# A change to a kernel

A Trainium2 kernel in raw Bass. Each change is traced through the code before it is run; then its result is given, and at the end why.

## The inputs

From the reference program:

~~~python
kernel_name = 'mk_xattn_seq_d2_seqx_r8_dc13a5'
~~~

The reference program's inputs, by name, type and shape:

~~~text
x: float32 [32, 56, 128]
ctx_1024: float32 [32, 1500, 128]
mask_BxS_bf0: bool [32, 56]
L0_xattn_sa_wqkv: float32 [128, 384]
L0_xattn_sa_wproj: float32 [128, 128]
L0_xattn_sa_bproj: float32 [128]
L0_xattn_ed_wkv: float32 [128, 256]
L0_xattn_ed_wq: float32 [128, 128]
L0_xattn_ed_wproj: float32 [128, 128]
L0_xattn_ed_bproj: float32 [128]
L0_xattn_ff_w1: float32 [128, 512]
L0_xattn_ff_b1: float32 [512]
L0_xattn_ff_w2: float32 [512, 128]
L0_xattn_ff_b2: float32 [128]
L0_xattn_ln1_g: float32 [128]
L0_xattn_ln1_b: float32 [128]
L0_xattn_ln2_g: float32 [128]
L0_xattn_ln2_b: float32 [128]
L0_xattn_ln3_g: float32 [128]
L0_xattn_ln3_b: float32 [128]
L1_xattn_attn_norm_w: float32 [128]
L1_xattn_to_qkv_w: float32 [128, 3072]
L1_xattn_to_out_w: float32 [1024, 128]
L1_xattn_persist_mem: float32 [16, 16, 64]
L1_xattn_mem_pool_norm_w: float32 [128]
L1_xattn_to_mem_tokens_w: float32 [128, 128]
L1_xattn_ff_norm_w: float32 [128]
L1_xattn_ff_w1: float32 [128, 682]
L1_xattn_ff_b1: float32 [682]
L1_xattn_ff_w2: float32 [341, 128]
L1_xattn_ff_b2: float32 [128]
~~~

## The kernel

This version passes the check below. Parts that the changes do not touch are left out, as marked.

~~~python
from contextlib import ExitStack
import numpy as np
import concourse.bass as bass
from concourse import mybir
F32 = mybir.dt.float32
F16 = mybir.dt.float16
BF16 = mybir.dt.bfloat16
I32 = mybir.dt.int32
ALU = mybir.AluOpType
ACT = mybir.ActivationFunctionType
AX = mybir.AxisListType
B, T, C = 32, 56, 128
J = 1500
H0, D0 = 16, 8
H1, D1 = 16, 64
NPAIR = B // 2
TP = 64
# ... lines 18 to 21 left out
U = 4
DFF, DFFP = 341, 384
PREFIX, NM = 32, 16
NK1 = T + 1 + PREFIX - NM
EPS0, EPS1 = 1e-5, 1.1920929e-07
def constants():
    p = np.arange(128)
    ident = np.eye(128, dtype=np.float32)
# ... lines 30 to 36 left out
    causal1 = np.zeros((128, NK1), np.float32)
# ... lines 38 to 48 left out
def program(nc, dram):
    ctx = ExitStack()
    with ctx:
        def sb(name, shape, dt=F32):
            return ctx.enter_context(nc.sbuf_tensor(name + "_sb", shape, dt))
        def sem(name):
            return ctx.enter_context(nc.semaphore(name))
        ps_a = ctx.enter_context(nc.psum_tensor("ps_a", [128, 1024], F32))
        ps_b = ctx.enter_context(nc.psum_tensor("ps_b", [128, 1024], F32))
        ps_c = ctx.enter_context(nc.psum_tensor("ps_c", [128, 1024], F32))
        ps_d = ctx.enter_context(nc.psum_tensor("ps_d", [128, 1024], F32))
        banks = [(ps_a, ps_b, ps_c, ps_d)[n // 2][:, 512 * (n % 2):512 * (n % 2) + 512] for n in range(8)]
        const = sb("const", [128, CONST_WIDTH])
        at = 0
        ident = const[:, at:at + 128]; at += 128
# ... lines 64 to 67 left out
        causal1 = const[:, at:at + NK1]; at += NK1
# ... lines 69 to 72 left out
        x_all = sb("x_all", [128, NPAIR, C])
        on_all = sb("on_all", [128, B, TP])
        pool_all = sb("pool_all", [128, B])
        NJ = H1 // 2
        w_qk1 = sb("w_qk1", [128, 2, 1024])
        w_v1 = sb("w_v1", [128, 1024])
        w_out1 = sb("w_out1", [128, NJ, C])
        w_mem = sb("w_mem", [128, C])
        w_up1 = sb("w_up1", [128, 6, 128])
        w_down1 = sb("w_down1", [128, 3, C])
        cols1 = sb("cols1", [128, 3 + 6])
        row_b1 = sb("row_b1", [128, C])
        persist_k = sb("persist_k", [128, NJ, NM])
        loaded1 = sem("loaded1")
        n_loads1 = 16 * 9
        early = ExitStack()
        def sbe(name, shape, dt=F32):
            return early.enter_context(nc.sbuf_tensor(name + "_sb", shape, dt))
# ... lines 91 to 96 left out
        rstd = sbe("rstd", [128, NPAIR])
# ... lines 98 to 106 left out
        def sbm(name, shape, dt=F32):
            return self_only.enter_context(nc.sbuf_tensor(name + "_sb", shape, dt))
# ... lines 109 to 115 left out
        context_in = [sem(f"cross_context_in{r}") for r in range(3)]
        def load_context(sp, b, r):
            sp.dma_start(context[r][:], dram["ctx"][b].rearrange("(p k) c -> p k c", k=KT)).then_inc(context_in[r], 16)
        loaded = sem("loaded")
        steps_counted = sem("steps_counted")
# ... lines 121 to 129 left out
        def rsqrt(ve, link, y, v, tmp, eps):
            link(nc.vector.tensor_scalar(v, v, eps, None, ALU.add))
            rsqrt_guess(link, y, v)
            for _ in range(3):
                rsqrt_step(link, y, v, tmp)
        def chain(eng, semaphore, base, per):
            count = [0]
            def link(ins):
                count[0] += 1
                ins.then_inc(semaphore, 1)
                eng.wait_ge(semaphore, base + count[0])
# ... lines 141 to 144 left out
        x_clear, x_loaded = sem("x_clear"), sem("x_loaded")
# ... lines 146 to 151 left out
        Q = {n: context_in if n == "context_in" else [sem(f"cross_{n}{r}") for r in range(3)] if n.endswith("_in") else sem("cross_" + n) for n in per}
        ln_chain, sum_chain, cleared = sem("ln_chain"), sem("sum_chain"), sem("cleared")
        NLN = 9
        A = {n: sem("rows_" + n) for n in ("z_ready", "zt_done", "xn3_ready", "xn1_ready", "z2_ready", "z2t_done",
                                           "xq_ready", "q2_done", "q_high", "q_high_out", "q_low", "q_low_out", "scales_ready")}
        ln_rows = sem("ln_rows")
        NLINKS_SELF = 17 + 2 + 2 + 11
        queries_in = [sem(f"cross_queries_in{r}") for r in range(2)]
        def context_sums(pool, b, r):
            link, ends = chain(pool, sum_chain, b * 3, 3)
            rows = context[r]
# ... lines 163 to 168 left out
        def context_normed(r, first=0, end=KT):
# ... lines 170 to 175 left out
        def context_deviation(pool, b):
            link, ends = chain(pool, ln_chain, b * NLN, NLN)
            mu, var, tmp, rstd = ln[:, 0, :], ln[:, 1, :], ln[:, 3, :], ln[:, 4, :]
# ... lines 179 to 187 left out
            nc.gpsimd.tensor_tensor(ln[:, 5, :], mu, rstd, ALU.mult).then_inc(Q["stats_ready"], 1)
            ends()
        with self_only, ExitStack() as p1:
            def sb1(name, shape, dt=F32):
                return p1.enter_context(nc.sbuf_tensor(name + "_sb", shape, dt))
# ... lines 193 to 206 left out
            NIT = NPAIR // U
# ... lines 208 to 211 left out
            S = {n: sem("self_" + n) for n in names}
            dve1 = sem("dve1")
# ... lines 214 to 218 left out
            with nc.Block() as block:
# ... lines 220 to 253 left out
                def _(pe):
# ... lines 255 to 272 left out
                    pe.wait_ge(A["xn1_ready"], NIT)
# ... lines 274 to 280 left out
                    def scores0(i, u):
# ... lines 282 to 290 left out
                        for b2 in range(2):
                            for half in range(2):
                                rows = slice(64 * half, 64 * half + 64)
# ... lines 294 to 362 left out
                def _(act):
# ... lines 364 to 368 left out
                    def keys_out(i):
                        act.wait_ge(S["k_done"], i + 1)
                        nc.scalar.copy(k0[:], banks[5]).then_inc(S["k0_ready"], 1)
                    def queries_out(i):
                        act.wait_ge(S["q_done"], i + 1)
                        nc.scalar.mul(q0[:], banks[4], float(C) ** -0.5).then_inc(S["q0_ready"], 1)
                    for i in range(NIT):
# ... lines 376 to 385 left out
                        for step in range(U + 2):
# ... lines 387 to 393 left out
                            for part in range(2) if u >= 0 else []:
# ... lines 395 to 397 left out
                                nc.scalar.copy(e0_t[u % 2][:, 4 * part:4 * part + 4, :],
                                               banks[3 + 4 * part].rearrange("p (c t) -> p c t", c=4)).then_inc(S["et_ready"], 1)
# ... lines 400 to 402 left out
                        nc.scalar.copy(o0_t[:], banks[1]).then_inc(S["o0t_ready"], 1)
# ... lines 404 to 406 left out
                def _(pool):
                    nc.gpsimd.memset(x_all[:], 0.0).then_inc(x_clear, 1)
# ... lines 409 to 445 left out
                def _(ve):
# ... lines 447 to 463 left out
                    for q in range(NIT):
                        ve.wait_ge(A["xn3_ready"], q + 1)
                        nc.vector.tensor_scalar(xn[:, q, 0, :], banks[q], cols[:, 0:1], cols[:, 1:2], ALU.mult,
                                                ALU.add).then_inc(A["xn1_ready"], 1)
# ... lines 468 to 481 left out
                    def rows_counted(first, end):
                        for n in range(first, end):
                            ins = nc.vector.bn_stats(stats[:, n, :], r1[:, n, :])
                        row_link(ins)
                        for n in range(first, end):
                            ins = nc.vector.bn_aggr(meanvar[:, n, :], stats[:, n, :])
                        row_link(ins)
                    for i in range(NIT):
# ... lines 490 to 511 left out
                        for u in range(U):
# ... lines 513 to 516 left out
                            if u == 1:
                                wait("v_done")
                                nc.vector.tensor_tensor(v_wide[:].rearrange("p n c h d -> p (n c) h d"),
                                                        ps_d[:, :].rearrange("p (n h d) -> p n h d", h=2, d=D0),
                                                        own_half.unsqueeze(1).unsqueeze(3).broadcast_to([128, 16 * U, 2, D0]),
                                                        ALU.mult).then_inc(S["v_ready"], 1)
# ... lines 523 to 540 left out
                        nc.vector.tensor_tensor(o0[:].rearrange("p (n d) -> p n d", d=D0),
                                                banks[0].rearrange("p (n d) -> p n d", d=D0),
                                                s_sum[:].rearrange("p u h -> p (u h)").unsqueeze(2).broadcast_to([128, U * H0, D0]),
                                                ALU.mult).then_inc(S["o0_ready"], 1)
# ... lines 545 to 547 left out
        with ExitStack() as p2:
            def sb2(name, shape, dt=F32):
                return p2.enter_context(nc.sbuf_tensor(name + "_sb", shape, dt))
# ... lines 551 to 577 left out
            keys_filled = [sem(f"keys_filled{r}") for r in range(3)]
            NG = NPAIR // U
            first_queries = sem("first_queries")
# ... lines 581 to 588 left out
            o_chain = sem("o_chain")
            m_chain = sem("m_chain")
# ... lines 591 to 623 left out
            with nc.Block() as block:
# ... lines 625 to 655 left out
                def _(sp):
                    def fill_keys(r):
                        sp.dma_start(keys[r][3:128:PARTS, :, 0:J], dram["ones"]).then_inc(keys_filled[r], 16)
# ... lines 659 to 706 left out
                def _(pe):
# ... lines 708 to 726 left out
                    def emit(b, r, has):
# ... lines 728 to 739 left out
                        def rows_turn(q):
                            pe.wait_ge(A["z2_ready"], q + 1)
                            if q > 0:
                                pe.wait_ge(A["q_low"], q)
                            for u in range(U):
                                last = nc.tensor.transpose(ps_d[:, 128 * u:128 * u + 128], z2[:, U * q + u, :], ident)
                            last.then_inc(A["z2t_done"], 1)
# ... lines 747 to 767 left out
                        for s in range(KT):
# ... lines 769 to 832 left out
                            if has(-1) and s == O_BACK:
                                wait("o_rows_ready", -1, 1)
                                alone(pe)
                                nc.tensor.transpose(misc[:, 0:T], o_rows[:], ident[0:T, 0:T]).then_inc(Q["o_rows_t_done"], 1)
                            if has(1) and s == NEG:
# ... lines 838 to 842 left out
                                nc.tensor.transpose(misc[0:8, 0:2 * T], neg_max[:], ident[0:2 * T, 0:2 * T]).then_inc(Q["neg_t_done"], 1)
# ... lines 844 to 852 left out
                def _(act):
# ... lines 854 to 857 left out
                    def rows_turned(q):
                        act.wait_ge(A["z2t_done"], q + 1)
                        nc.scalar.activation(xq[:, q, :], ps_d[:, 0:512], ACT.Identity, bias=cols[:, 3:4],
                                             scale=cols[:, 2:3]).then_inc(A["xq_ready"], 1)
                    def rows_normed(q):
                        for n in range(U * q, U * q + U):
                            ins = nc.scalar.activation(z2[:, n, :], r1[:, n, :], ACT.Identity, bias=newton[:, n:n + 1],
                                                       scale=rstd[:, n:n + 1])
                        ins.then_inc(A["z2_ready"], 1)
# ... lines 867 to 872 left out
                    def queries_high(q):
                        act.wait_ge(A["q2_done"], q + 1)
                        nc.scalar.mul(q_half(q, 0), ps_d[:, 0:512], float(C) ** -0.5).then_inc(A["q_high"], 1)
# ... lines 876 to 880 left out
                    def emit(b, r, has):
# ... lines 882 to 887 left out
                        for s in range(KT):
# ... lines 889 to 898 left out
                            if s > 0 and has(0):
                                wait("scores_done", 0, s + 1)
                                wait("pv_done", 0, s - 1)
                                nc.scalar.activation(probs[s % 2][:].rearrange("p (e n) -> p e n", e=2),
                                                     halves(ps_a[:, :]), ACT.Exp).then_inc(Q["probs_ready"], 1)
# ... lines 904 to 906 left out
                            if has(4) and s == SUM:
                                wait("pool_done", 4, 1)
                                nc.scalar.copy(pool_all[:, b + 4:b + 5], misc[:, 0:1]).then_inc(Q["pooled"], 1)
                            if s == 0 and has(0):
                                wait("scores_done", 0, s + 1)
                                wait("pv_done", 0, s - 1)
                                nc.scalar.activation(probs[s % 2][:].rearrange("p (e n) -> p e n", e=2),
                                                     halves(ps_a[:, :]), ACT.Exp).then_inc(Q["probs_ready"], 1)
# ... lines 915 to 930 left out
                def _(ve):
                    nc.vector.memset(xs_t[:, J:JP], 0.0).then_inc(cleared, 1)
                    row_link, _ = chain(ve, ln_rows, NLINKS_SELF, 0)
                    def rows_normed(q):
                        for n in range(U * q, U * q + U):
                            ins = nc.vector.tensor_scalar(z2[:, n, :], r1[:, n, :], meanvar[:, n, 0:1], rstd[:, n:n + 1],
                                                          ALU.subtract, ALU.mult)
                        ins.then_inc(A["z2_ready"], 1)
                    def queries_low(q):
                        ve.wait_ge(A["q_high"], q + 1)
                        nc.vector.scalar_tensor_tensor(q_half(q, 1), ps_d[:, 0:512], float(C) ** -0.5, q_half(q, 0),
                                                       ALU.mult, ALU.subtract).then_inc(A["q_low"], 1)
# ... lines 943 to 953 left out
                    def clear(first, end):
                        for r in range(first, end):
# ... lines 956 to 959 left out
                            nc.vector.memset(keys[r][:, :, J:JP], 0.0).then_inc(cleared, 1)
                    def emit(b, r, has):
# ... lines 962 to 969 left out
                        for s in range(KT):
# ... lines 971 to 982 left out
                            if has(-1) and s == O_ROWS:
# ... lines 984 to 987 left out
                                rows = o_rows[:].rearrange("p (e q h d) -> p e q h d", e=2, q=4, h=2)
# ... lines 989 to 1016 left out
        with ExitStack() as p3:
            def sb3(name, shape, dt=F32):
                return p3.enter_context(nc.sbuf_tensor(name + "_sb", shape, dt))
            NB = 2 * U
            NIT = NPAIR // U
            NKM = T + 1
            SC = 4 * NK1
            half_gate_b = sb3("half_gate_b", [128, 3])
            ident16 = sb3("ident16", [128, 128], BF16)
            causal16 = sb3("causal16", [128, 4, NK1], BF16)
            mem_rows = sb3("mem_rows", [B, C])
            mem_cols = sb3("mem_cols", [128, B])
            mem_t = sb3("mem_t", [128, B])
            mem_k = sb3("mem_k", [128, NJ, B])
            st_all = sb3("st_all", [128, NPAIR + 1, 6])
            mv_all = sb3("mv_all", [128, NPAIR + 1, 2])
            ms_all = sb3("ms_all", [128, 3, NPAIR + 1])
            xm = sb3("xm", [128, B, TP])
            half_one = sb3("half_one", [128, 1])
            st1 = sb3("st1", [128, U, 6])
            mv1 = sb3("mv1", [128, U, 2])
            ms1 = sb3("ms1", [128, 3, U])
            h = sb3("h", [128, U, C])
            normed = sb3("normed", [128, U, C])
            NTURN = 4
# ... lines 1042 to 1051 stand in the diff
            o1_t = [sb3(f"o1_t{n}", [128, NJ, 128]) for n in range(U)]
            h_t = sb3("h_t", [128, U * 128])
            gate_e = sb3("gate_e", [128, 3, U * 128])
            y = sb3("y", [128, U, C])
            per3 = dict(turn_done=16, turn_read=16, sines=16, rotated=16, v_done=NB, v_ready=NB, s_done=2 * U,
# ... lines 1057 to 1059 left out
            names = ["h_ready", "hn_ready", "ht_done", "ht_ready", "down_done", "y_ready", *per3]
            R = {n: sem("segment_" + n) for n in names}
            stored = sem("stored")
            loaded_v = sem("loaded_v")
            persist_ready = sem("persist_ready")
# ... lines 1065 to 1070 stand in the diff
            WEIGHTED = {2: ((0, 0),), 3: ((0, 1),), 5: ((1, 0),), 6: ((1, 1),), 8: ((2, 0),), 9: ((2, 1),), 11: ((3, 0), (3, 1))}
# ... lines 1072 to 1077 stand in the diff
                    if not isinstance(value, int) or value > 0:
                        eng.wait_ge(R[n], value)
                return wait
            def up_banks(i, m):
                return (banks[2 * m], banks[2 * m + 1]) if i == NIT - 1 else (banks[6], banks[7])
            def slice_of(n):
                return n // 4 % 2, n % 4 + 4 * (n // 8)
            def scores1(u):
                return (ps_a, ps_b)[u % 2][:, :].rearrange("p (r n) -> p r n", r=2)[:, :, 0:SC].rearrange(
                    "p r (j k) -> p r j k", j=4)
            def s1_view(u, half):
                return s1[u][:, 8 * half:8 * half + 8, :].rearrange("p (r j) k -> p r j k", r=2)
            def top1(u, half):
                return s1_max[:, u, 8 * half:8 * half + 8].rearrange("p (r j) -> p r j", r=2)
            with nc.Block() as block:
                @block.sync
                def _(sp):
                    for b2 in range(NB):
                        sp.dma_start(v1[NKM:NK1, b2, :], dram["persist_v"]).then_inc(loaded_v, 16)
                    sp.wait_ge(loaded_v, 16 * NB)
                    sp.sem_inc(stored, 1)
                    for i in range(NIT):
                        sp.wait_ge(R["y_ready"], i + 1)
                        for b2 in range(2):
                            sp.dma_start(dram["out"].rearrange("(i u b) t c -> i b t u c", b=2, u=U)[i, b2],
                                         y[64 * b2:64 * b2 + T, :, :]).then_inc(stored, 16)
                    sp.wait_ge(stored, 32 * NIT + 1)
                @block.gpsimd
                def _(pool):
# ... lines 1107 to 1113 stand in the diff
                        for n in range(16):
                            wait("turn_read", n + 1)
                            kind, j = slice_of(n)
                            dst = k1[:, j, :, 0:T] if kind else q1[:, j, :].rearrange("p (b t) -> p b t", t=TP)[:, :, 0:T]
                            a, b = turn_a[n % NTURN], turn_b[n % NTURN]
                            nc.gpsimd.tensor_tensor(b[:], b[:], sin[:, 0:T].unsqueeze(1).broadcast_to([128, NB, T]), ALU.mult
                                                    ).then_inc(R["sines"], 1)
                            wait("sines", n + 1)
                            nc.gpsimd.tensor_tensor(dst, a[:], b[:], ALU.add).then_inc(R["rotated"], 1)
                    def softmax(i):
                        wait = waiter3(pool, i)
                        def normalise(u):
                            wait("sum_ready", u + 1)
                            nc.gpsimd.tensor_tensor(s1[u][:], s1[u][:],
                                                    s1_sum[:, u, :].unsqueeze(2).broadcast_to([128, 16, NK1]),
                                                    ALU.mult).then_inc(R["e_normal"], 1)
                        for u in range(U):
# ... lines 1131 to 1134 left out
                            nc.gpsimd.tensor_tensor(s1_view(u, 1), s1_view(u, 1),
                                                    top1(u, 1).unsqueeze(3).broadcast_to([128, 2, 4, NK1]),
# ... lines 1137 to 1139 left out
                    rotate(0)
                    for i in range(NIT):
                        softmax(i)
                        if i + 1 < NIT:
# ... lines 1144 to 1150 stand in the diff
                            last = nc.tensor.matmul(banks[4 + q][:, 128 * u:128 * u + 128],
# ... lines 1152 to 1181 stand in the diff
                    def values1(i, u, half):
                        wait = waiter3(pe, i)
                        if u > 0:
                            wait("v_ready", 2 * u + half - 1)
                        else:
                            wait("o_ready", 2 * U, -1)
                        rows = xm[:, NB * i + 2 * u:NB * i + 2 * u + 2, :].rearrange("p b t -> p (b t)")
                        nc.tensor.matmul(banks[4 + half], rows, w_v1[:, 512 * half:512 * half + 512], start=True, stop=True
                                         ).then_inc(R["v_done"], 1)
# ... lines 1191 to 1261 left out
                    def mlp_up(i, m):
# ... lines 1263 to 1265 left out
                        elif i < NIT - 1:
# ... lines 1267 to 1271 left out
                    def mlp_down(i):
                        wait = waiter3(pe, i)
                        wait("up_ready", 3)
                        for u in range(U):
                            for m in range(3):
                                last = nc.tensor.matmul(banks[6][:, 128 * u:128 * u + 128], gate_e[:, m, 128 * u:128 * u + 128],
                                                        w_down1[:, m, :], start=(m == 0), stop=(m == 2))
                        last.then_inc(R["down_done"], 1)
                    def mlp(i, n):
                        if n == HT_AT:
                            mlp_turned(i)
                        if n in UP_AT:
# ... lines 1284 to 1293 stand in the diff
                        wait = waiter3(pe, i)
                        for half in range(2):
                            wait("rotated", 8 + 8 * half)
                            for u in range(U):
                                scores(i, half, u)
                                if i > 0 and half == 0:
                                    values1(i, u // 2, u % 2)
                        for n in range(16):
                            for u in OUT.get(n, ()) if i > 0 else ():
                                out(i - 1, u)
                            if i + 1 < NIT:
                                projected(i + 1, n)
                            late = LATE_VALUES.get(n, ()) if i > 0 else ()
                            for u, half in late[:1]:
                                values1(i, u, half)
                            for u, part in TURNED.get(n, ()):
                                turned(i, u, part)
                            for u, half in late[1:]:
                                values1(i, u, half)
                            for u, half in WEIGHTED.get(n, ()):
                                weighted(i, u, half)
                            if i > 0:
                                mlp(i - 1, n + EARLIER * (i == NIT - 1))
                    for u in range(U):
                        out(NIT - 1, u)
                    for n in range(16):
                        mlp(NIT - 1, n)
# ... lines 1321 to 1333 stand in the diff
                        for b2 in range(2):
                            ins = nc.scalar.copy(v1[0:NKM, 2 * u + b2, 512 * half:512 * half + 512],
                                                 banks[4 + half][64 * b2:64 * b2 + NKM, :])
                        ins.then_inc(R["v_ready"], 1)
                    def exp1(i, u):
# ... lines 1339 to 1341 left out
                        nc.scalar.activation(s1[u][:], s1[u][:], ACT.Exp, scale=float(D1) ** -0.5).then_inc(R["e_ready"], 1)
                    def turned(i, u, part):
# ... lines 1344 to 1347 left out
                        nc.scalar.copy(e1_t[u % 2][:, 4 * part:4 * part + 4, :],
                                       banks[2 + part % 2][0:NK1, :].rearrange("p (n t) -> p n t", n=4)).then_inc(R["et_ready"], 1)
                    def weighted(i, u, half):
# ... lines 1351 to 1353 left out
                        nc.scalar.copy(o1_t[u][:, 4 * half:4 * half + 4, :],
                                       banks[4 + half].rearrange("p (n t) -> p n t", n=4)).then_inc(R["o_ready"], 1)
                    def mlp(i, n):
                        wait = waiter3(act, i)
                        if n == HT_AT:
                            wait("ht_done")
                            nc.scalar.activation(h_t[:], banks[6], ACT.Identity, scale=cols1[:, 2:3]).then_inc(R["ht_ready"], 1)
                        if n in UP_AT:
                            m = UP_AT.index(n)
                            wait("up_done", m + 1)
                            nc.scalar.activation(gate_e[:, m, :], up_banks(i, m)[1], ACT.Tanh,
                                                 bias=half_gate_b[:, m:m + 1], scale=0.5).then_inc(R["gate_tanh"], 1)
# ... lines 1366 to 1373 stand in the diff
                            values1(i, u // 2, u % 2)
                        for u in range(U + 1):
                            if u < U:
                                wait("s_top", u + 1)
# ... lines 1378 to 1380 left out
                        for n in range(16):
                            late = LATE_VALUES.get(n, ()) if i > 0 else ()
                            for u, half in late[:1]:
                                values1(i, u, half)
                            for u, part in TURNED.get(n, ()):
                                turned(i, u, part)
                            for u, half in late[1:]:
                                values1(i, u, half)
                            for u, half in WEIGHTED.get(n, ()):
                                weighted(i, u, half)
                            if i > 0:
                                mlp(i - 1, n + EARLIER * (i == NIT - 1))
                    for n in range(16):
                        mlp(NIT - 1, n)
# ... lines 1395 to 1440 stand in the diff
                        wait = waiter3(ve, i)
                        link = tail[i][0]
                        ms, rstd, tmp = ms1[:, 0, :], ms1[:, 1, :], ms1[:, 2, :]
                        if n == NORM_AT[0]:
                            wait("out_done", U)
                            nc.vector.tensor_tensor(h[:], banks[7].rearrange("p (u c) -> p u c", u=U),
                                                    x_all[:, U * i:U * i + U, :], ALU.add).then_inc(R["h_ready"], 1)
                            wait("h_ready")
                            for u in range(U):
                                ins = nc.vector.bn_stats(st1[:, u, :], h[:, u, :])
                            link(ins)
                        if n == NORM_AT[1]:
                            for u in range(U):
                                ins = nc.vector.bn_aggr(mv1[:, u, :], st1[:, u, :])
                            link(ins)
                            link(nc.vector.tensor_tensor(ms, mv1[:, :, 0], mv1[:, :, 0], ALU.mult))
                            link(nc.vector.tensor_tensor(ms, ms, mv1[:, :, 1], ALU.add))
                        if n == NORM_AT[2]:
                            rsqrt(ve, link, rstd, ms, tmp, EPS1)
                        if n == NORM_AT[3]:
                            for u in range(U):
                                ins = nc.vector.tensor_scalar(normed[:, u, :], h[:, u, :], ms1[:, 1, u:u + 1], None, ALU.mult)
                            ins.then_inc(R["hn_ready"], 1)
                    def mlp(i, n):
                        wait = waiter3(ve, i)
                        link, ends = tail[i]
                        if n - 1 in UP_AT:
# ... lines 1468 to 1472 left out
                            nc.vector.scalar_tensor_tensor(g, up, cols1[:, 3 + m:4 + m], g, ALU.add,
                                                           ALU.mult).then_inc(R["up_ready"], 1)
# ... lines 1475 to 1484 left out
                    def memory_keys(i):
                        main[i][0](nc.vector.tensor_copy(k1[:, :, :, T:NKM], mem_k[:, :, NB * i:NB * i + NB].unsqueeze(3)))
# ... lines 1487 to 1496 left out
                    def softmax(i):
                        wait = waiter3(ve, i)
                        link, ends = main[i]
                        def total(u):
                            wait("e_ready", u + 1)
                            link(nc.vector.reduce_sum(s1_sum[:, u, :], s1[u][:], AX.X))
                            link(nc.vector.scalar_tensor_tensor(s1_sum[:, u, :], s1[u][:, :, T], float(NM - 1), s1_sum[:, u, :],
                                                                ALU.mult, ALU.add))
                            nc.vector.reciprocal(s1_sum[:, u, :], s1_sum[:, u, :]).then_inc(R["sum_ready"], 1)
                        for u in range(U):
                            wait("s_done", u + 1)
                            link(nc.vector.reduce_max(top1(u, 0), scores1(u), AX.X))
                            nc.vector.tensor_tensor(s1_view(u, 0), scores1(u),
                                                    top1(u, 0).unsqueeze(3).broadcast_to([128, 2, 4, NK1]),
                                                    ALU.subtract).then_inc(R["s_read"], 1)
                        for u in range(U):
                            wait("s_done", U + u + 1)
                            nc.vector.reduce_max(top1(u, 1), scores1(u), AX.X).then_inc(R["s_top"], 1)
                            if u >= 2:
                                total(u - 2)
# ... lines 1517 to 1525 stand in the diff
                            memory_keys(i + 1)
                        for n in range(16):
                            if i + 1 < NIT:
                                rotate(i + 1, n)
                            if i > 0:
                                mlp_normed(i - 1, n + EARLIER * (i == NIT - 1))
                                mlp(i - 1, n + EARLIER * (i == NIT - 1))
                    for n in range(16):
                        mlp_normed(NIT - 1, n)
                        mlp(NIT - 1, n)
# ... lines 1536 to 1539 left out
INPUTS = {
    "x": ("x", lambda a: a),
    "ctx": ("ctx_1024", lambda a: a),
    "mask": ("mask_BxS_bf0", lambda a: as_words(a).reshape(1, B, T)),
# ... lines 1544 to 1598 left out
~~~

## The check

Each version is built for the chip and then run in the instruction-level simulator with its race detector on. The run must end, and the outputs must be finite and agree with the reference within bounds. A version can fail by a data race, a semaphore race, a deadlock, NaN or inf, wrong values, a read of memory that it has not written, or a refusal by the build. The simulator fills memory that was never written with NaN and refuses most reads of bytes that still belong to an earlier tile.

## Change 1, to the kernel above

~~~diff
--- before.py
+++ after.py
@@ -1042,10 +1042,11 @@
             turn_a = [sb3(f"turn_a{n}", [128, NB, T]) for n in range(NTURN)]
             turn_b = [sb3(f"turn_b{n}", [128, NB, T]) for n in range(NTURN)]
             q1 = sb3("q1", [128, NJ, U * 128])
-            normed_all = q1[:, 0:4, :].rearrange("p q (u c) -> p (q u) c", u=U)
             k1 = sb3("k1", [128, NJ, NB, NK1])
             v1 = sb3("v1", [NK1, NB, 1024])
             s1 = [sb3(f"s1_{u}", [128, 16, NK1]) for u in range(U)]
+            normed_all = [s1[q // 2][:].rearrange("p h k -> p (h k)")[:, 512 * (q % 2):512 * (q % 2) + 512].rearrange(
+                "p (u c) -> p u c", u=U) for q in range(NIT)]
             s1_max = sb3("s1_max", [128, U, 16])
             s1_sum = sb3("s1_sum", [128, U, 16])
             e1_t = [sb3(f"e1_t{n}", [NK1, 16, 128]) for n in range(2)]
@@ -1065,6 +1066,7 @@
             tail_chain, main_chain = sem("tail_chain"), sem("main_chain")
             mem_pe, mem_dve = sem("mem_pe"), sem("mem_dve")
             head_pe, head_act, head_dve = sem("head_pe"), sem("head_act"), sem("head_dve")
+            head_x, head_turned = sem("head_x"), sem("head_turned")
             NTAIL, NMAIN = 2 + 2 + 11 + 3 + 1, 1 + U + 2 * U
             TURNED = {0: ((0, 0), (0, 1)), 1: ((0, 2), (0, 3)), 2: ((1, 0), (1, 1)), 3: ((1, 2), (1, 3)), 5: ((2, 0), (2, 1)),
                       6: ((2, 2), (2, 3)), 8: ((3, 0), (3, 1)), 9: ((3, 2), (3, 3))}
@@ -1072,6 +1074,13 @@
             NORM_AT, HT_AT, UP_AT, DOWN_AT, OUT = (2, 3, 4, 5), 7, (8, 10, 12), 14, {0: (0, 1), 1: (2, 3)}
             LATE_VALUES = {0: ((2, 0), (2, 1)), 1: ((3, 0), (3, 1))}
             ROW_AT, Y_AT, EARLIER = 6, 15, 2
+            FIRST_VALUES = {n: (n - 6) for n in range(6, 14)}
+            FIRST_TURNS = {11: 1, 12: 2, 13: 3}
+            MEM = U
+            def stat_of(pair):
+                return pair if pair < U else pair + 1
+            def turn_bank(q):
+                return banks[(4, 6, 7, 6)[q]]
             def waiter3(eng, i):
                 def wait(n, k=1, d=0):
                     value = (i + d) * per3.get(n, 1) + k
@@ -1107,7 +1116,6 @@
                     pool.wait_ge(loaded1, n_loads1)
                     nc.gpsimd.tensor_copy(k1[:, :, :, NKM:NK1], persist_k[:].unsqueeze(2).broadcast_to([128, NJ, NB, NM])
                                           ).then_inc(persist_ready, 1)
-                    pool.wait_ge(head_pe, 8)
                     nc.gpsimd.memset(q1[:].rearrange("p j (b t) -> p (j b) t", t=TP)[:, :, T:TP], 0.0).then_inc(persist_ready, 1)
                     def rotate(i):
                         wait = waiter3(pool, i)
@@ -1144,7 +1152,7 @@
                             rotate(i + 1)
                 @block.tensor
                 def _(pe):
-                    nc.tensor.transpose(ps_a[0:B, 0:128], pool_all[:], ident).then_inc(mem_pe, 1)
+                    nc.tensor.transpose(ps_b[0:B, 0:128], pool_all[:], ident).then_inc(mem_pe, 1)
                     for q in range(4):
                         for u in range(U):
                             pair = U * q + u
@@ -1152,30 +1160,36 @@
                                                     on_all[:, 2 * pair:2 * pair + 2, :].rearrange("p b t -> p (b t)"),
                                                     w_projx[:], start=True, stop=True)
                         last.then_inc(head_pe, 1)
-                    pe.wait_ge(mem_dve, 1)
-                    nc.tensor.transpose(ps_a[:, 512:512 + B], mem_rows[:], ident[0:B, 0:B]).then_inc(mem_pe, 1)
-                    pe.wait_ge(mem_dve, 2)
-                    pe.wait_ge(loaded1, n_loads1)
-                    nc.tensor.matmul(ps_b[:, 0:B], w_mem[:], mem_cols[:], start=True, stop=True).then_inc(mem_pe, 1)
-                    for q in range(4):
+                    def rows_turn(q):
                         pe.wait_ge(head_dve, q + 1)
+                        if q > 0:
+                            pe.wait_ge(head_x, 4)
+                        if q == 3:
+                            pe.wait_ge(head_act, 2)
                         for u in range(U):
-                            last = nc.tensor.transpose(banks[4 + q][:, 128 * u:128 * u + 128], normed_all[:, U * q + u, :], ident)
-                        last.then_inc(head_pe, 1)
-                    pe.wait_ge(mem_dve, 3)
-                    pe.wait_ge(loaded1, n_loads1)
-                    for j in range(NJ):
-                        last = nc.tensor.matmul(ps_b[:, 512 + B * j:512 + B * j + B], w_qk1[:, 1, 128 * j:128 * j + 128],
-                                                mem_t[:], start=True, stop=True)
-                    last.then_inc(mem_pe, 1)
-                    pe.wait_ge(mem_dve, 5)
-                    pe.wait_ge(head_act, 4)
+                            last = nc.tensor.transpose(turn_bank(q)[:, 128 * u:128 * u + 128], normed_all[q][:, u, :], ident)
+                        last.then_inc(head_turned, 1)
+                    def memory(n):
+                        if n == 0:
+                            pe.wait_ge(mem_dve, 1)
+                            nc.tensor.transpose(ps_b[:, 128:128 + B], mem_rows[:], ident[0:B, 0:B]).then_inc(mem_pe, 1)
+                        if n == 1:
+                            pe.wait_ge(mem_dve, 2)
+                            nc.tensor.matmul(ps_b[:, 192:192 + B], w_mem[:], mem_cols[:], start=True, stop=True).then_inc(mem_pe, 1)
+                        if n == 3:
+                            pe.wait_ge(mem_dve, 3)
+                            for j in range(NJ):
+                                last = nc.tensor.matmul(ps_b[:, 512 + B * j:512 + B * j + B], w_qk1[:, 1, 128 * j:128 * j + 128],
+                                                        mem_t[:], start=True, stop=True)
+                            last.then_inc(mem_pe, 1)
                     def projected(i, n):
                         wait = waiter3(pe, i)
                         if n >= 2:
                             wait("turn_read", n - 1)
                         elif i > 0:
                             wait("s_copied", 3, -1)
+                        if n == 0:
+                            pe.wait_ge(head_act, i + 1)
                         kind, j = slice_of(n)
                         nc.tensor.matmul(banks[n % 2][:, 0:NB * T], w_qk1[:, kind, 128 * j:128 * j + 128],
                                          xm[:, NB * i:NB * i + NB, 0:T], start=True, stop=True).then_inc(R["turn_done"], 1)
@@ -1284,10 +1298,18 @@
                             mlp_up(i, UP_AT.index(n))
                         if n == DOWN_AT:
                             mlp_down(i)
+                    pe.wait_ge(loaded1, n_loads1)
+                    rows_turn(0)
                     for n in range(16):
                         projected(0, n)
-                        if n % 2 == 1:
-                            values1(0, n // 4, n // 2 % 2)
+                        memory(n)
+                        if n in FIRST_VALUES:
+                            if n == 6:
+                                pe.wait_ge(mem_dve, 4)
+                                pe.wait_ge(head_x, 4)
+                            values1(0, FIRST_VALUES[n] // 2, FIRST_VALUES[n] % 2)
+                        if n in FIRST_TURNS:
+                            rows_turn(FIRST_TURNS[n])
                     pe.wait_ge(persist_ready, 2)
                     pe.wait_ge(loaded_v, 16 * NB)
                     for i in range(NIT):
@@ -1321,13 +1343,12 @@
                 @block.scalar
                 def _(act):
                     act.wait_ge(loaded1, n_loads1)
-                    for q in range(4):
-                        act.wait_ge(head_pe, 4 + q + 1)
+                    def rows_turned(q):
+                        act.wait_ge(head_turned, q + 1)
                         nc.scalar.activation(xm[:, NB * q:NB * q + NB, 0:T],
-                                             banks[4 + q].rearrange("p (b t) -> p b t", t=TP)[:, :, 0:T],
+                                             turn_bank(q).rearrange("p (b t) -> p b t", t=TP)[:, :, 0:T],
                                              ACT.Identity, scale=cols1[:, 0:1]).then_inc(head_act, 1)
-                    act.wait_ge(head_act, 4)
-                    act.wait_ge(mem_dve, 5)
+                    rows_turned(0)
                     def values1(i, u, half):
                         wait = waiter3(act, i)
                         wait("v_done", 2 * u + half + 1)
@@ -1366,8 +1387,11 @@
                             wait("gate_tanh", m + 1)
                             nc.scalar.activation(gate_e[:, m, :], gate_e[:, m, :], ACT.Identity,
                                                  bias=half_one[:, 0:1], scale=0.5).then_inc(R["gate_half"], 1)
-                    for n in range(8):
-                        values1(0, n // 2, n % 2)
+                    for n in range(16):
+                        if n in FIRST_VALUES:
+                            values1(0, FIRST_VALUES[n] // 2, FIRST_VALUES[n] % 2)
+                        if n in FIRST_TURNS:
+                            rows_turned(FIRST_TURNS[n])
                     for i in range(NIT):
                         wait = waiter3(act, i)
                         for u in range(U if i > 0 else 0):
@@ -1395,46 +1419,66 @@
                 @block.vector
                 def _(ve):
                     link, _ = chain(ve, sem("mem_chain"), 0, 0)
-                    link(nc.vector.memset(st_all[:, NPAIR, :], 1.0))
+                    link(nc.vector.memset(st_all[:, MEM, :], 1.0))
                     link(nc.vector.memset(half_one[:], 0.5))
                     link(nc.vector.memset(xm[:, :, T:TP], 0.0))
                     ve.wait_ge(mem_pe, 1)
-                    link(nc.vector.tensor_scalar(mem_rows[:], ps_a[0:B, 0:128], 1.0 / J, None, ALU.mult))
-                    nc.vector.bn_stats(st_all[0:B, NPAIR, :], mem_rows[:])
-                    for q in range(4):
+                    link(nc.vector.tensor_scalar(mem_rows[:], ps_b[0:B, 0:128], 1.0 / J, None, ALU.mult))
+                    nc.vector.bn_stats(st_all[0:B, MEM, :], mem_rows[:])
+                    def rows_added(q):
                         ve.wait_ge(head_pe, q + 1)
                         rows = x_all[:, U * q:U * q + U, :]
-                        link(nc.vector.tensor_tensor(rows, banks[4 + q].rearrange("p (u c) -> p u c", u=U), rows, ALU.add))
-                    for pair in range(NPAIR):
-                        ins = nc.vector.bn_stats(st_all[:, pair, :], x_all[:, pair, :])
-                    link(ins)
-                    for pair in range(NPAIR + 1):
-                        ins = nc.vector.bn_aggr(mv_all[:, pair, :], st_all[:, pair, :])
-                    link(ins)
-                    ms, rstd, tmp = ms_all[:, 0, :], ms_all[:, 1, :], ms_all[:, 2, :]
-                    link(nc.vector.tensor_tensor(ms, mv_all[:, :, 0], mv_all[:, :, 0], ALU.mult))
-                    link(nc.vector.tensor_tensor(ms, ms, mv_all[:, :, 1], ALU.add))
-                    rsqrt(ve, link, rstd, ms, tmp, EPS1)
-                    nc.vector.tensor_scalar(mem_rows[:], mem_rows[:], ms_all[0:B, 1, NPAIR:NPAIR + 1], None, ALU.mult
+                        nc.vector.tensor_tensor(rows, banks[4 + q].rearrange("p (u c) -> p u c", u=U), rows, ALU.add).then_inc(head_x, 1)
+                    def rows_counted(q):
+                        ve.wait_ge(head_x, q + 1)
+                        for pair in range(U * q, U * q + U):
+                            ins = nc.vector.bn_stats(st_all[:, stat_of(pair), :], x_all[:, pair, :])
+                        link(ins)
+                    def scales(first, end):
+                        for n in range(first, end):
+                            ins = nc.vector.bn_aggr(mv_all[:, n, :], st_all[:, n, :])
+                        link(ins)
+                        ms, rstd, tmp = ms_all[:, 0, first:end], ms_all[:, 1, first:end], ms_all[:, 2, first:end]
+                        link(nc.vector.tensor_tensor(ms, mv_all[:, first:end, 0], mv_all[:, first:end, 0], ALU.mult))
+                        link(nc.vector.tensor_tensor(ms, ms, mv_all[:, first:end, 1], ALU.add))
+                        rsqrt(ve, link, rstd, ms, tmp, EPS1)
+                    def rows_normed(q):
+                        for pair in range(U * q, U * q + U):
+                            ins = nc.vector.tensor_scalar(normed_all[q][:, pair % U, :], x_all[:, pair, :],
+                                                          ms_all[:, 1, stat_of(pair):stat_of(pair) + 1], None, ALU.mult)
+                        ins.then_inc(head_dve, 1)
+                    def memory(n):
+                        if n == 0:
+                            ve.wait_ge(mem_pe, 2)
+                            ve.wait_ge(loaded1, n_loads1)
+                            nc.vector.tensor_scalar(mem_cols[:], ps_b[:, 128:128 + B], cols1[:, 1:2], None, ALU.mult).then_inc(mem_dve, 1)
+                            link(nc.vector.tensor_scalar(half_gate_b[:], cols1[:, 6:9], 0.5, None, ALU.mult))
+                            link(nc.vector.tensor_copy(ident16[:], ident))
+                            link(nc.vector.tensor_copy(causal16[:], causal1.unsqueeze(1).broadcast_to([128, 4, NK1])))
+                        if n == 1:
+                            ve.wait_ge(mem_pe, 3)
+                            nc.vector.tensor_copy(mem_t[:], ps_b[:, 192:192 + B]).then_inc(mem_dve, 1)
+                            ve.wait_ge(mem_dve, 3)
+                            nc.vector.tensor_scalar(xm[:, :, T:NKM], mem_t[:].unsqueeze(2), float(NM), None, ALU.mult).then_inc(mem_dve, 1)
+                        if n == 4:
+                            ve.wait_ge(mem_pe, 4)
+                            nc.vector.tensor_copy(mem_k[:], ps_b[:, 512:768].rearrange("p (j b) -> p j b", j=NJ)).then_inc(mem_dve, 1)
+                            ve.wait_ge(mem_dve, 5)
+                    def others(n):
+                        if n in (0, 1, 2):
+                            rows_added(n + 1)
+                        if n in (3, 4, 5):
+                            rows_counted(n - 2)
+                        if n == 6:
+                            scales(U + 1, NPAIR + 1)
+                        if n in (7, 8, 9):
+                            rows_normed(n - 6)
+                    rows_added(0)
+                    rows_counted(0)
+                    scales(0, U + 1)
+                    rows_normed(0)
+                    nc.vector.tensor_scalar(mem_rows[:], mem_rows[:], ms_all[0:B, 1, MEM:MEM + 1], None, ALU.mult
                                             ).then_inc(mem_dve, 1)
-                    for pair in range(NPAIR):
-                        ins = nc.vector.tensor_scalar(normed_all[:, pair, :], x_all[:, pair, :], ms_all[:, 1, pair:pair + 1],
-                                                      None, ALU.mult)
-                        if pair % U == U - 1:
-                            ins.then_inc(head_dve, 1)
-                    ve.wait_ge(mem_pe, 2)
-                    ve.wait_ge(loaded1, n_loads1)
-                    nc.vector.tensor_scalar(mem_cols[:], ps_a[:, 512:512 + B], cols1[:, 1:2], None, ALU.mult).then_inc(mem_dve, 1)
-                    link(nc.vector.tensor_scalar(half_gate_b[:], cols1[:, 6:9], 0.5, None, ALU.mult))
-                    link(nc.vector.tensor_copy(ident16[:], ident))
-                    link(nc.vector.tensor_copy(causal16[:], causal1.unsqueeze(1).broadcast_to([128, 4, NK1])))
-                    ve.wait_ge(mem_pe, 3)
-                    nc.vector.tensor_copy(mem_t[:], ps_b[:, 0:B]).then_inc(mem_dve, 1)
-                    ve.wait_ge(mem_dve, 3)
-                    nc.vector.tensor_scalar(xm[:, :, T:NKM], mem_t[:].unsqueeze(2), float(NM), None, ALU.mult).then_inc(mem_dve, 1)
-                    ve.wait_ge(mem_pe, 4)
-                    nc.vector.tensor_copy(mem_k[:], ps_b[:, 512:768].rearrange("p (j b) -> p j b", j=NJ)).then_inc(mem_dve, 1)
-                    ve.wait_ge(mem_dve, 5)
                     tail = [chain(ve, tail_chain, i * NTAIL, NTAIL) for i in range(NIT)]
                     main = [chain(ve, main_chain, i * NMAIN, NMAIN) for i in range(NIT)]
                     def mlp_normed(i, n):
@@ -1517,9 +1561,11 @@
                         total(U - 2)
                         total(U - 1)
                         ends()
-                    memory_keys(0)
                     for n in range(16):
                         rotate(0, n)
+                        memory(n)
+                        others(n)
+                    memory_keys(0)
                     for i in range(NIT):
                         softmax(i)
                         if i + 1 < NIT:
~~~

### Trace

1. Hunks in order.
 - `normed_all` moves from `q1` to `s1[0]`/`s1[1]`.
 - New semaphores `head_x` and `head_turned`; new tables `FIRST_VALUES`, `FIRST_TURNS`, `MEM`, `stat_of`, `turn_bank`.
 - GpSimd loses `pool.wait_ge(head_pe, 8)`.
 - TensorE: the pool transpose goes to bank 2; the memory products use banks 2 and 3; row turns use banks 4, 6, 7, 6; `mem_dve` 5 and `head_act` 4 waits go; `projected(i, 0)` waits `head_act` i+1; the head loop interleaves `memory`, `values1` and `rows_turn`.
 - ScalarE: `rows_turned` is interleaved with `values1`.
 - VectorE: statistics are split in two; `memory(n)` and `others(n)` run inside the `rotate(0, n)` loop; `memory_keys(0)` moves from before that loop to after it.

2. `normed_all` bounds. NK1 = 56+1+32-16 = 73, so an s1 tile holds 16*73 = 1168 fp32 per partition. The slices are 0:512 and 512:1024, and each splits into 4 x 128. q = 0,1 lie in `s1[0]`, q = 2,3 in `s1[1]`. The first overwriter is `softmax(0)` on VectorE, behind `wait("s_done", 1)`. That increment comes from a matmul issued after all four `rows_turn`, and matmuls complete in program order. No clobber.

3. `q1` memset without the `head_pe` wait. Nothing else now uses `q1` before `rotate(0)` on the same GpSimd queue, and the dst covers 0:T while the memset covers T:TP. TensorE waits `persist_ready` 2. Closed.

4. Statistics. `stat_of` gives 0..3 for pairs 0..3 and 5..16 for pairs 4..15, with MEM = 4. `scales(0, 5)` reads entries 0..4; the mem entry is written by the memset and `bn_stats`, ahead of linked instructions. `scales(5, 17)` runs at n = 6 after `rows_counted(1..3)` at n = 3,4,5, each linked. `rows_normed(1..3)` follows at 7,8,9. Sizes match `[NPAIR + 1]` = 17. Correct values.

5. Head banks. Projection q lands in bank 4+q and is read by `rows_added(q)` with `head_x` q+1. `rows_turn(0)` into bank 4 waits `head_dve` 1, which follows `head_x` 1. ScalarE reads it and raises `head_act` to 1, which `projected(0, 0)` awaits. `values1` at n = 6 waits `head_x` 4, so bank 5 is free too. `rows_turn(1)` to bank 6 and `rows_turn(2)` to bank 7 wait `head_x` 4; `rows_turn(3)` to bank 6 waits `head_act` 2. Every reuse has its wait.

6. Can the interleave deadlock?
 - TensorE n = 0: `memory(0)` waits `mem_dve` 1, raised before VectorE's loop.
 - n = 1: `mem_dve` 2 comes from VectorE `memory(0)`, which needs `mem_pe` 2, already issued.
 - n = 3: `mem_dve` 3 comes from VectorE `memory(1)`.
 - n = 6: `mem_dve` 4 from the same place, and `head_x` 4 from `others(2)`.
 - n = 11: `values1(0,2,1)` waits `v_ready` 4; ScalarE has issued it by its n = 9. `rows_turn(1)` waits `head_dve` 2, from `others(7)`.
 - n = 13: `values1(0,3,1)` waits `v_ready` 6, given at ScalarE n = 11 before `rows_turned(1)`; then `head_act` 2.
 No cycle.

7. `xm`. `values1(0, ..)` reads all 64 columns: 0:56 behind `head_act` 1, column 56 behind `mem_dve` 4, and the rest from the linked memset before it. `projected` reads only 0:T, disjoint from VectorE's write of column T. For later segments `projected(i, 0)` waits `head_act` i+1, and `values1(i, ..)` is issued afterwards. Closed.

8. Bank 3. The `mem_k` copy at VectorE n = 4 reads `ps_b[:, 512:768]`. TensorE no longer waits `mem_dve` 5. The next bank 3 writer is `scores(0, 0, 1)`, behind `wait("rotated", 8)`. Slice 7's rotation needs VectorE's `rotate(0, 7)`, which is after `memory(4)` and its `ve.wait_ge(mem_dve, 5)`. Ordered.

9. `memory_keys(0)` writes `k1[:, :, :, T:NKM]`, column 56 of each key row. Its consumer is `scores(0, half, u)`, whose NK1-wide output spans all 73 key columns. What orders write before read? Formerly the copy preceded `rotate(0, 0)` on VectorE and was linked, so `rotated` 8 implied it. Now VectorE issues rotate(0,0), ..., rotate(0,15) and only then `memory_keys(0)`.

10. The TensorE waits after the change are `persist_ready` 2 (GpSimd, columns 57:73), `loaded_v`, and `rotated` 8. Slices 0..7 satisfy the last while VectorE may still be around n = 8. `projected(0, 15)` adds `turn_read` 14. The bodies of `scores` and `rotate` are left out. `scores(0, 0, 0)` overwrites banks 0 and 1, so a wait for `turn_read` 16 is needed there. Even that increment belongs to `rotate(0, 15)`, issued before `memory_keys(0)`, so it says nothing about the later copy. The link increments `main_chain`, on which no printed TensorE line waits.

11. Do later segments suggest a hidden wait? `memory_keys(i + 1)` stands before the `rotate(i + 1, n)` loop, so `rotated` covers it there and no separate wait is needed. Only segment 0 loses its order. For half 1, `rotated` 16 also depends only on `rotate(0, 15)`.

12. Timing at the boundary: TensorE can begin as soon as VectorE finishes its last PSUM read, while the small `k1` copy is only then starting. The unordered read may also meet bytes not yet written in this phase. The primary fault is the missing order.

13. Ranking: step 9's unordered pair, VectorE write of `k1` column 56 against TensorE's scores read in segment 0, is the only fault found. It holds on every schedule unless the unseen body of `scores` has a wait that covers the copy, such as one on `main_chain`. The forecast is a data race; an unwritten read from the same column is the second form.

Verdict before the run: it fails with a data race (chance of passing: 17 in 100).

### Result

The version failed with a data race.

~~~text
RaceCondition: Single-core race (core 0)
READ(k1_sb) without proper synchronization with prior op WRITE(k1_sb) which is DVE instruction #1348, but this READ is only synchronized with DVE instructions through #1347.
Prior Instruction I-21447 : DVE TensorCopy out=[dt.float32@k1_sb_set+56:[[4672, 128], [73, 64]]] in=[dt.float32@mem_k_sb_set:[[256, 128], [32, 8], [1, 8]]]  update:S[main_chain]++1
Current Instruction I-18822 :  PE Matmult out=[dt.float32@ps_a_set:[[1024, 64], [1, 73]]] in=[dt.float32@k1_sb_set:[[4672, 64], [1, 73]], dt.float32@q1_sb_set:[[4096, 64], [1, 64]]] start_tensor_calc=False stop_tensor_calc=True tile_size=(64, 64) tile_position=(0, 0) 
~~~

## Trying a fix

Step 9 found it: the DVE TensorCopy raising `main_chain`, instruction #1348, is `memory_keys(0)`; the PE Matmult reading `k1_sb` belongs to `scores`, synchronised only through #1347. The copy must precede `rotate(0, 7)`, so `rotated` 8 covers it; right after `memory(4)`, `mem_k` is ready.

~~~diff
--- before.py
+++ after.py
@@ -1566,5 +1566,6 @@
                         memory(n)
                         others(n)
-                    memory_keys(0)
+                        if n == 4:
+                            memory_keys(0)
                     for i in range(NIT):
                         softmax(i)
~~~

At n = 4 the copy follows `mem_dve` 5, and its link waits before `rotate(0, 5)`. The `turn_read` increments of slices 5 to 7 then follow it, so `rotated` 8 should order it before both score halves. It stays the first link of `main[0]`, so `NMAIN` is unchanged, and GpSimd writes other `k1` columns. No wait cycle appears: `mem_pe` 4 needs only earlier slices. The remaining risk is a hidden second race in the interleaved head. Chance of passing: 88 in 100.

The patched version passed the check.

The run confirms that the copy at `n == 4` is ordered before the score reads; the patched version was not run on a chip. It cures the fault and gives up only the copy's place after the rotations. By the same inference `n == 5` or `n == 6` would serve too; neither was run. "must precede `rotate(0, 7)`" is too strict: the read was synchronised through #1347, long after that rotation. That `rotated` 8 covers the copy rests on the left-out body of VectorE's `rotate`; GpSimd's is printed and waits for `turn_read`.

## Why change 1 failed

Engines run in parallel and only semaphores order them, as the Trainium skill's architecture page states. An awaited increment covers what its engine completed before it, not what is issued later. Before the change, the linked copy preceded every rotation, so any later rotation's increment carried it to TensorE. A chip would be harmed too: the matmul could take old bytes in column 56 (not run).

The trace in hindsight. Steps 9 and 10 decided it: the moved copy is issued after `rotate(0, 15)` and raises only `main_chain`. The recounts hold: 73 key columns, 1168 elements per s1 tile, `v_ready` 4 and 6, `mem_dve` up to 5.

Step 10 inferred a wait for `turn_read` 16 from the reuse of banks 0 and 1, since the bodies are left out. The message's bound agrees with an order that reaches the last rotation, without naming the semaphore. Step 13's reservation about an unseen `main_chain` wait is settled: the read had none covering the copy. The read of bytes not yet written in step 12 would be a consequence of the same fault, and the patched version showed no second one.

To carry over. When a write is moved later on its engine past instructions whose semaphore increments a consumer on another engine awaits, check that some increment the consumer awaits, directly or through another engine, is raised by the write itself or after it has completed; an increment raised before that covers nothing of it.
